# A change to a kernel

A Trainium2 kernel in raw Bass. Each change is traced through the code before it is run; then its result is given, and at the end why.

## The inputs

The reference program's inputs, by name, type and shape:

~~~text
L0_attn_a_x: float32 [4, 512, 128]
L0_attn_a_in_proj_w: float32 [256, 128]
L0_attn_a_conv_w: float32 [128, 8]
L0_attn_a_conv_b: float32 [128]
L0_attn_a_x_proj_w: float32 [40, 128]
L0_attn_a_dt_proj_w: float32 [128, 8]
L0_attn_a_dt_proj_b: float32 [128]
L0_attn_a_A_log: float32 [128, 16]
L0_attn_a_D_param: float32 [128]
L0_attn_a_out_proj_w: float32 [128, 128]
L0_attn_a_ln1_g: float32 [128]
L0_attn_a_ln1_b: float32 [128]
L0_attn_a_ln2_g: float32 [128]
L0_attn_a_ln2_b: float32 [128]
L0_attn_a_w1: float32 [512, 128]
L0_attn_a_b1: float32 [512]
L0_attn_a_w2: float32 [128, 512]
L0_attn_a_b2: float32 [128]
L0_attn_b_ln1_g: float32 [128]
L0_attn_b_ln1_b: float32 [128]
L0_attn_b_Wqkv: float32 [128, 384]
L0_attn_b_bqkv: float32 [384]
L0_attn_b_Wo: float32 [128, 128]
L0_attn_b_bo: float32 [128]
L0_attn_b_ln2_g: float32 [128]
L0_attn_b_ln2_b: float32 [128]
L0_attn_b_W1: float32 [128, 512]
L0_attn_b_b1: float32 [512]
L0_attn_b_W2: float32 [512, 128]
L0_attn_b_b2: float32 [128]
L0_ffn_gate_w: float32 [128, 24]
L0_ffn_gate_b: float32 [24]
L0_ffn_w1: float32 [24, 128, 512]
L0_ffn_b1: float32 [24, 512]
L0_ffn_w2: float32 [24, 512, 128]
L0_ffn_b2: float32 [24, 128]
~~~

## The kernel

This version passes the check below. Parts that the changes do not touch are left out, as marked.

~~~python
from contextlib import ExitStack
import numpy as np
import concourse.bass as bass
from concourse import mybir
P = 128
D = 128
NB = 4
T = 512
TT = T // P
NT = NB * TT
NS = 16
NCONV = 8
# ... lines 13 to 32 left out
LEAD = 4
# ... lines 34 to 40 left out
AX_X = mybir.AxisListType.X
class Core:
    def __init__(self, nc, ctx, io, out):
        self.nc, self.ctx, self.io, self.out = nc, ctx, io, out
        self.bank = ctx.enter_context(nc.psum_tensor("bank", [P, 8, T], F32))
        self.X = self.sb("X", [P, NT, D])
        self.rows0 = self.sb("rows0", [P, NT, ROW])
        self.XN = self.rows0[:, :, 0:D]
        self.UN = self.sb("UN", [P, NT, D])
        self.ident = self.sb("ident", [P, P])
        self.identb = self.sb("identb", [P, P], BF16)
        self.half = self.sb("half", [P, NT])
# ... lines 53 to 57 left out
        self.results = nc.dram_tensor("results", ((TOPK * NT + SLOT_TILES) * P, D), F32).ap()
        self.consts_in = self.sem("consts_in")
        self.work = self.sb("work", [P, 2 * NB, T])
        self.gate = self.sb("gate", [P, TOPK, NT])
# ... lines 62 to 70 left out
    def sem(self, name, ctx=None):
        return (ctx or self.ctx).enter_context(self.nc.semaphore(name))
    def tiles(self, k):
        return self.bank[:, k, :].rearrange("p (t n) -> p t n", n=P)
class Stage:
    def __init__(self, core, tag):
        self.core, self.tag, self.ctx = core, tag, ExitStack()
# ... lines 78 to 80 left out
    def sem(self, name):
        s = self.core.sem(f"{self.tag}_{name}", self.ctx)
        self.sems.append(s)
        return s
# ... lines 85 to 88 left out
    def part(self, tag):
# ... lines 90 to 106 left out
        self.st, self.tag = st, tag
    def sb(self, name, shape, dt=F32):
        return self.st.sb(f"{self.tag}_{name}", shape, dt)
    def sem(self, name):
        return self.st.sem(f"{self.tag}_{name}")
    def lead(self, name):
        return self.st.lead(f"{self.tag}_{name}")
class Norm:
    def __init__(self, st, name, of=None):
        self.again = of is not None
        self.stats = of.stats if of else st.sb(name + "_stats", [P, NT, 6])
        self.mv = of.mv if of else st.sb(name + "_mv", [P, NT, 2])
        self.ve = st.sb(name + "_ve", [P, NT])
        self.rs = st.sb(name + "_rs", [P, NT])
        self.negmean = st.sb(name + "_negmean", [P, NT])
        self.shift = st.sb(name + "_shift", [P, NT])
# ... lines 123 to 127 left out
        self.normed = st.sem(name + "_normed")
# ... lines 129 to 137 left out
def norm_apply(v, ln, src, dst, b):
    v.wait_ge(ln.mean_var_ready, b * TT + TT)
    v.wait_ge(ln.rstd_ready, b + 1)
    for i in range(b * TT, b * TT + TT):
        v.tensor_scalar(dst[:, i, :], src[:, i, :], ln.mv[:, i, 0:1], ln.rs[:, i:i + 1],
                        ALU.subtract, ALU.mult).then_inc(ln.normed, 1)
def norm_scalar(act, ln, src, dst, b):
    act.wait_ge(ln.shift_ready, b + 1)
    for i in range(b * TT, b * TT + TT):
        act.activation(dst[:, i, :], src[:, i, :], ACT.Identity, bias=ln.shift[:, i:i + 1],
                       scale=ln.rs[:, i:i + 1]).then_inc(ln.normed, 1)
# ... lines 149 to 162 left out
def combine(v, core, added, b, layer):
    tiles = range(b * TT, b * TT + TT)
    v.wait_ge(core.back_in[b], 16 * TOPK * layer)
    for k in range(TOPK):
        if k:
            v.wait_ge(added[0], b * TT + TT)
        for i in tiles:
            v.scalar_tensor_tensor(out=core.X[:, i, :], in0=core.back[k][:, i, :], scalar=core.gate[:, k, i:i + 1],
                                   in1=core.X[:, i, :], op0=ALU.mult, op1=ALU.add).then_inc(added[k], 1)
class Experts:
    def __init__(self, core, st, layer, ln_in, room):
        self.core, self.layer, self.ln_in = core, layer, ln_in
        st = self.st = st.part(f"e{layer}")
        sb, sem, lead = st.sb, st.sem, st.lead
# ... lines 177 to 181 left out
        self.numbers = sb("numbers", [P, TOPK, NT])
# ... lines 183 to 186 left out
        self.expert = sb("expert", [P, NT, TOPK])
        self.joined = sb("joined", [P, 2, NE])
        self.carry = sb("carry", [P, NB + 1, NE], BF16)
        self.slotf, self.slot = sb("slotf", [P, NT, TOPK]), sb("slot", [P, NT, TOPK], U32)
# ... lines 191 to 197 left out
        self.gdiff, self.gexp, self.gsum = (sb(n, [P, NT]) for n in ("gdiff", "gexp", "gsum"))
# ... lines 199 to 206 left out
        self.score, self.best, self.best_at = scratch(NT, NE), scratch(NT, 8), scratch(NT, 8, dt=U32)
# ... lines 208 to 260 left out
    def sync(self, sp):
        e, core = self, self.core
        sp.wait_ge(core.sent, 16 * TOPK * NT * e.layer)
# ... lines 264 to 275 left out
        for b in range(NB):
            for k in range(TOPK):
                sp.dma_start(core.back[k][:, b * TT:b * TT + TT, :],
                             results[:, k * NT + b * TT:k * NT + b * TT + TT, :]).then_inc(core.back_in[b], 16)
        if e.layer == 2:
            for b in range(NB):
                sp.wait_ge(e.added[1], b * TT + TT)
                sp.dma_start(core.out[b].rearrange("(t p) d -> p t d", p=P), core.X[:, b * TT:b * TT + TT, :])\
                    .then_inc(e.stored, 16)
            sp.wait_ge(e.stored, 16 * NB)
    def send(self, g, b, k):
# ... lines 287 to 291 left out
        if k == 0:
            g.wait_ge(e.ln_in.normed, b * TT + TT)
# ... lines 294 to 299 left out
        e, core = self, self.core
# ... lines 301 to 305 left out
    def copy(self, act, b):
# ... lines 307 to 309 left out
        act.activation(e.xT[:, b % 2, :], e.core.bank[:, e.T_BANK, :], ACT.Identity).then_inc(e.xT_ready, 1)
        act.activation(e.rows1[:, b * TT:b * TT + TT, 0:D], e.core.XN[:, b * TT:b * TT + TT, :],
                       ACT.Identity).then_inc(e.rows1_ready, 1)
    def scalar(self, act):
        e, core = self, self.core
# ... lines 315 to 376 left out
    def vector(self, v):
        e, core, X, XF = self, self.core, self.core.X, self.core.XN
# ... lines 379 to 388 left out
        v.tensor_tensor(e.tile_start[:], e.tile_end[:], e.ntile[:], ALU.subtract).then_inc(e.route_end, 1)
# ... lines 390 to 393 left out
        v.scalar_tensor_tensor(out=e.begun[:], in0=e.tile_start[:], scalar=number, in1=e.terms[:, 0, :],
                               op0=ALU.is_le, op1=ALU.subtract).then_inc(e.route_end, 1)
# ... lines 396 to 409 left out
        v.tensor_tensor(e.gdiff[:], e.best[:, :, 1], e.best[:, :, 0], ALU.subtract).then_inc(e.gdiff_ready, 1)
# ... lines 411 to 416 left out
        for j in range(SLOT_TILES + 3):
# ... lines 418 to 441 left out
            if 0 <= j - SKIP_AT < NT:
                v.tensor_tensor(X[:, j - SKIP_AT, :], X[:, j - SKIP_AT, :], XF[:, j - SKIP_AT, :], ALU.add)\
                    .then_inc(e.skip_added, 1)
        v.wait_ge(e.gate_step, 3)
        v.wait_ge(e.skip_added, NT)
# ... lines 447 to 450 left out
    def turn(self, pe, b):
        e, core = self, self.core
# ... lines 453 to 455 left out
        pe.wait_ge(e.ln_in.normed, b * TT + TT)
# ... lines 457 to 461 left out
        e, core = self, self.core
# ... lines 463 to 484 left out
        e, core = self, self.core
# ... lines 486 to 520 left out
def mamba(core, st):
    nc, io, bank, X = core.nc, core.io, core.bank, core.X
# ... lines 523 to 541 left out
    spare = core.UN[:].rearrange("p t d -> p (t d)")
# ... lines 543 to 547 left out
    sz_rows1, bc_xT, dx_tiles = st.sb("sz_rows1", [P, NT * ROW]), st.sb("bc_xT", [P, 2 * T]), st.sb("dx_tiles", [P, AHEAD * ROW + 2 * FB * P])
# ... lines 549 to 553 left out
    UN, UT = token_major(work[:, 0:NB, :]), work[:, NB:2 * NB, :]
    EXPV, RELU = work[:, 0:NB, :], work[:, NB:2 * NB, :]
    hc = core.UN[:].rearrange("p (b t) d -> p b (t d)", t=TT)
# ... lines 557 to 573 left out
    ln_x, ln_1, ln_2, ln_next = (Norm(st, n) for n in ("ln_x", "ln_1", "ln_2", "ln_next"))
# ... lines 575 to 587 left out
    with nc.Block() as block:
        W_LOADS = 12
        @block.sync
        def _(sp):
            for b in range(NB):
                sp.dma_start(X[:, b * TT:b * TT + TT, :], io["x"][b].rearrange("(t p) d -> p t d", p=P)).then_inc(x_in[b], 16)
# ... lines 594 to 627 left out
        def _(g):
# ... lines 629 to 632 left out
            for ln in (ln_x, ln_1):
                for b in range(NB):
                    norm_pool(g, core, ln, b)
            g.wait_ge(ln_x.normed, NT)
            g.wait_ge(w_in, 16 * W_LOADS)
            g.tensor_tensor(X[:], X[:], b2[:].unsqueeze(1).to_broadcast([P, NT, D]), ALU.add).then_inc(b2_added, 1)
# ... lines 639 to 651 left out
            for b in range(NB):
                g.tensor_tensor(X[:, b * TT:b * TT + TT, :], X[:, b * TT:b * TT + TT, :],
# ... lines 654 to 667 left out
        def _(act):
            st.set_leads(act)
            for b in range(NB):
                norm_scalar(act, ln_x, X, X1, b)
# ... lines 672 to 674 left out
            def turned(b):
                act.wait_ge(un_turned, b + 1)
                act.activation(UT[:, b, :], bank[:, b, :], ACT.Identity, bias=vec[:, LN1B:LN1B + 1],
                               scale=vec[:, LN1G:LN1G + 1]).then_inc(uT_ready, 1)
            def projected(b):
# ... lines 680 to 682 left out
                act.activation(xpad[:, NCONV - 1:], bank[:, 4, :], ACT.Identity).then_inc(xpad_ready, 1)
# ... lines 684 to 714 left out
            for k in range(NB * NS):
# ... lines 716 to 718 left out
                if on_pool(k + 2):
                    act.wait_ge(b_ready, LEAD + k + 3)
                    act.activation(dbx[3], bank[:, 4 + k % 2, :], ACT.Identity).then_inc(b_copied, 1)
                act.wait_ge(c_ready, LEAD + k + 1)
                act.wait_ge(hc_ready, LEAD + k - 1)
                act.activation(c_sb[:, k % 2, :], bank[:, 6 + k % 2, :], ACT.Identity).then_inc(c_copied, 1)
            def turned_xa(b):
                act.wait_ge(xa_turned, LEAD + b + 1)
                act.activation(UT2[:, b, :], bank[:, b, :], ACT.Identity, bias=vec[:, LN2B:LN2B + 1],
                               scale=vec[:, LN2G:LN2G + 1]).then_inc(xaT_ready, 1)
            act.wait_ge(proj_ready, NB)
            norm_scalar(act, ln_2, XA, UN2, 0)
            for b in range(1, NB):
                norm_scalar(act, ln_2, XA, UN2, b)
# ... lines 733 to 749 left out
        def _(v):
            for b in range(NB):
                v.wait_ge(x_in[b], 16)
                norm_stats(v, ln_x, X, b)
# ... lines 754 to 758 left out
            for b in range(NB):
                v.wait_ge(ln_x.normed, b * TT + TT)
                norm_stats(v, ln_1, X1, b)
                if b >= 1:
                    norm_apply(v, ln_1, X1, UN, b - 1)
            norm_apply(v, ln_1, X1, UN, NB - 1)
            def split(b):
# ... lines 766 to 770 left out
                v.tensor_tensor(rest[:], bank[0:96, 3, :], BC[:, b, :], ALU.subtract).then_inc(split_step, 1)
# ... lines 772 to 775 left out
                v.tensor_tensor(BC[64:96, b, :], rest[64:96, :], mid[64:96, :], ALU.subtract).then_inc(bc_split, 1)
# ... lines 777 to 789 left out
            v.scalar_tensor_tensor(out=EXPV, in0=DX[:], scalar=1.0, in1=EXPV,
                                   op0=ALU.subtract, op1=ALU.subtract).then_inc(delta_step, 1)
            v.wait_ge(delta_step, 1)
            v.wait_ge(relu_ready, LEAD + NB)
            v.tensor_tensor(RELU, RELU, EXPV, ALU.subtract).then_inc(delta_step, 1)
# ... lines 795 to 834 left out
            def finish(b):
                v.wait_ge(ffn_ready, LEAD + b + 1)
                v.tensor_tensor(X[:, b * TT:b * TT + TT, :], X[:, b * TT:b * TT + TT, :], core.tiles(b % 2),
                                ALU.add).then_inc(x_done, 1)
                v.wait_ge(x_done, LEAD + b + 1)
                norm_stats(v, ln_next, X, b)
            for b in range(NB):
# ... lines 842 to 844 left out
                norm_apply(v, ln_next, X, core.XN, b)
# ... lines 846 to 851 left out
        def _(pe):
            pe.wait_ge(w_in, 16 * W_LOADS)
            pe.wait_ge(core.consts_in, 16)
            def turn(b):
                pe.wait_ge(ln_1.normed, b * TT + TT)
                for t in range(TT):
                    tr = pe.transpose(core.tiles(b)[:, t, :], UN[:, b * TT + t, :], core.ident[:])
# ... lines 859 to 936 left out
            def turn_xa(b):
                pe.wait_ge(ln_2.normed, b * TT + TT)
# ... lines 939 to 971 left out
            e.grade(pe, 1)
            feed_forward(3, 1)
            e.rank(pe, 1)
            for b in range(2, NB):
                e.turn(pe, b)
                e.grade(pe, b)
                e.rank(pe, b)
            e.tensor(pe)
def attention(core, st):
    nc, io, bank, X = core.nc, core.io, core.bank, core.X
    UNITS = NB * NH // 4
    ROWS = 6 * HD
    Q_PARTS = ((0, 0, 0), (1, 1), (2,))
    K_PARTS = ((0, 1, 2), (0, 1), (0,))
    PLACED = len(Q_PARTS)
    SCALE = 1.0 / float(np.sqrt(HD))
    ROT = (7, 0)
    stacks = nc.dram_tensor("stacks", (2, NB, NH, ROWS, T), BF16).ap()
    vec = st.sb("vec", [P, 6])
    LN1G, LN1B, LN2G, LN2B, BQ, BK = range(6)
    wqkv = st.sb("wqkv", [P, 3 * D])
    bv = st.sb("bv", [P, D])
    rot = st.sb("rot", [P, P])
    turn_odd = st.sb("turn_odd", [P, 2, T])
    cos, sin = turn_odd[:, 0, :], turn_odd[:, 1, :]
    wo = st.sb("wo", [P, D])
    bo, b2 = st.sb("bo", [P, D]), st.sb("b2", [P, D])
    w1, b1 = st.sb("w1", [P, FF]), st.sb("b1", [P, FB])
    w2 = st.sb("w2", [P, FB, D])
    hide = st.sb("hide", [P, 2, 2, P], BF16)
    XB = core.XN
    v_tiles = st.sb("v_tiles", [P, AHEAD * ROW + 2 * FB * P])
    V = v_tiles[:, 0:NT * D].rearrange("p (t d) -> p t d", d=D)
    A = st.sb("A", [P, NT, D])
    turned = st.sb("turned", [P, 2, T])
    uT = [turned[:, p, :] for p in range(2)]
    front = st.sb("front", [P, 5 * T])
    qk = front[:, 3 * T:].rearrange("p (x n) -> p x n", n=T)
    tabs = st.sb("tabs", [P, NE * D])
    hT = [core.work[:, NB * p:NB * p + NB, :] for p in range(2)]
    ropes = A[:].rearrange("p (b t) d -> p b (t d)", t=TT)
    side, turnedqk = ([x[:, 2 * i:2 * i + 2, :] for x in (ropes, hT[1])] for i in range(2))
    va = [tabs[:, (4 + p) * T:(5 + p) * T].rearrange("p (t h c) -> p t h c", h=4, c=32) for p in range(2)]
    peak = [st.sb(f"peak{p}", [P, TT, 2, 2]) for p in range(2)]
    shift = [st.sb(f"shift{p}", [P, TT, 2, 64], BF16) for p in range(2)]
    low = [turned[:, 1, p * T // 2:(p + 1) * T // 2].bitcast(BF16) for p in range(2)]
    low_turned = bank[:, 6, 0:T // 2].bitcast(BF16)
    spread = st.sb("spread", [P, 4, P], BF16)
    UN = core.UN
    un_halves = UN[:].rearrange("p t d -> p (t d)").rearrange("p (k a n) -> p k a n", k=2, a=2)
    prob = [un_halves[:, 0], un_halves[:, 1], hT[1][:, 0:2, :], hT[1][:, 2:4, :], turn_odd[:]]
    token_major = lambda x: x.rearrange("p b (t d) -> p (b t) d", d=D)
    oT = turned[:, 0, :]
    rsum = st.sb("rsum", [P, TT, 4])
    aT = uT
    XA = V
    spaces = [tabs[:, 0:4 * T].bitcast(BF16).rearrange("p (s n) -> p s n", n=T), hT[0][:].rearrange("p f n -> p (f n)").bitcast(BF16)
              .rearrange("p (s n) -> p s n", n=T)]
    QS, KS = ([spaces[q // 2][:, 4 * (q % 2) + 2 * x:4 * (q % 2) + 2 * x + 2, :] for q in range(4)] for x in range(2))
    parts = [front[:, 0:3 * T].bitcast(BF16).rearrange("p (i n) -> p i n", n=T), hT[0][:].rearrange("p f n -> p (f n)").bitcast(BF16)
             .rearrange("p (i n) -> p i n", n=T)]
    part = [[[parts[p][:, 3 * x + i, :] for i in range(3)] for x in range(2)] for p in range(2)]
    qkv_in, rope_in, w_in = st.sem("qkv_in"), st.sem("rope_in"), st.sem("w_in")
    low_set, va_set = st.sem("low_set"), st.sem("va_set")
    ln_0, ln_2, ln_next = (Norm(st, n) for n in ("ln_0", "ln_2", "ln_next"))
    ln_1 = Norm(st, "ln_1", of=ln_0)
    added = [st.sem("first_added"), st.sem("second_added")]
    un_turned, uT_ready, q_ready, k_ready = map(st.lead, ("un_turned", "uT_ready", "q_ready", "k_ready"))
    qk_ready, rot_ready, v_ready, v_kept = map(st.lead, ("qk_ready", "rot_ready", "v_ready", "v_kept"))
    cos_ready, sin_ready, rope_ready = map(st.lead, ("cos_ready", "sin_ready", "rope_ready"))
    part_ready = [st.sem(f"part_ready{x}") for x in range(2)]
    part_out = [[st.sem(f"part_out{x}_{p}") for p in range(2)] for x in range(2)]
    unit_in = [st.sem(f"unit_in{q}") for q in range(4)]
    va_ready = st.lead("va_ready")
    peak_scored, peak_read = st.lead("peak_scored"), st.lead("peak_read")
    scored, exp_ready = map(st.lead, ("scored", "exp_ready"))
    shift_hi, shift_ready = st.lead("shift_hi"), st.lead("shift_ready")
    shift_turned, low_ready = st.lead("shift_turned"), st.lead("low_ready")
    av_done = [st.lead(f"av_done{n}") for n in range(3)]
    oT_ready, oT_turned, rsum_ready, a_ready = map(st.lead, ("oT_ready", "oT_turned", "rsum_ready", "a_ready"))
# ... lines 1052 to 1058 stand in the diff
    ACROSS, FIRST, LAST = (0, 1), 2, 4
    group = lambda a, n=ROWS: slice(64 * a, 64 * a + n)
    scores_of = lambda q, k: FIRST + 2 * ((q + k) % 2)
    def sweep(eng, prepare, step):
        prepare()
        for q in range(4):
            step(q, 0, q, 2, first=(q == 0))
        with eng.Fori(1, UNITS // 4 - 1) as i:
            for q in range(4):
                step(i * 4 + q, i, q, 2)
        for q in range(4):
            step(UNITS - 4 + q, UNITS // 4 - 1, q, min(2, 3 - q))
    def after(i, q, n):
        return i + (q + n) // 4, (q + n) % 4
    W_LOADS = 8
    UT = A[:].rearrange("p (b t) d -> p b (t d)", t=TT)
    plain = A[:].rearrange("p t d -> p (t d)")
    spare = UN[:].rearrange("p t d -> p (t d)")
    room = dict(scratch=spare, w1b=spare, rows1=front[:, 0:NT * ROW], xT=turn_odd[:].rearrange("p a n -> p (a n)"), b2all=tabs[:],
                xs=v_tiles[:, 0:AHEAD * ROW], hid=v_tiles[:, AHEAD * ROW:], ysb=plain[:, 0:4 * D], xsT=plain[:, 4 * D:6 * D])
    e = Experts(core, st, 2, ln_next, room)
    with nc.Block() as block:
        @block.sync
        def _(sp):
            for dst, name in ((vec, "vec_b"), (wqkv, "wqkv")):
                sp.dma_start(dst[:], io[name]).then_inc(qkv_in, 16)
            sp.dma_start(bv[:], io["bv"].partition_broadcast(P)).then_inc(qkv_in, 16)
            for dst, name in ((rot, "rot"), (cos, "cos"), (sin, "sin")):
                sp.dma_start(dst[:], io[name]).then_inc(rope_in, 16)
            for dst, name in ((hide, "hide"), (spread, "spread"),
                              (wo, "wo"), (w1, "b_w1"), (b1, "b_b1_t")):
                sp.dma_start(dst[:], io[name]).then_inc(w_in, 16)
            for dst, name in ((bo, "bo"), (b2, "b_b2")):
                sp.dma_start(dst[:], io[name].partition_broadcast(P)).then_inc(w_in, 16)
            sp.dma_start(w2[:], io["b_w2"].rearrange("(f p) n -> p f n", p=P)).then_inc(w_in, 16)
            e.load_tables(sp)
            placed = stacks.rearrange("x b h (d r) n -> x (b h d) r n", d=HD)
            def keep(b, p):
                for x, runs in ((0, Q_PARTS), (1, K_PARTS)):
                    sp.wait_ge(part_ready[x], b + 1)
                    r = 0
                    for run in runs:
                        n, i = len(run), 3 * x + run[0]
                        src = parts[p][:, i:i + n, :] if run[0] < run[-1] else parts[p][:, i, :].unsqueeze(1).to_broadcast([P, n, T])
                        sp.dma_start(placed[x, b * P:b * P + P, r:r + n, :], src).then_inc(part_out[x][p], 16)
                        r += n
            flat = stacks.rearrange("x b h r n -> x (b h) r n")
            def load(u, q):
                for x, S in ((0, QS), (1, KS)):
                    src = flat[x, bass.ds(u * 4, 4)].rearrange("(a s) r n -> a r s n", a=2)
                    for a in range(2):
                        sp.dma_start(S[q][64 * a:64 * a + ROWS, :, :], src[a]).then_inc(unit_in[q], 16)
            keep(0, 0)
            keep(1, 1)
            for x in range(2):
                sp.wait_ge(part_out[x][0], 16 * PLACED)
            load(0, 0)
            keep(2, 0)
            load(1, 1)
            keep(3, 1)
            for x in range(2):
                for p in range(2):
                    sp.wait_ge(part_out[x][p], 16 * PLACED * 2)
            load(2, 2)
            load(3, 3)
            with sp.Fori(0, UNITS // 4 - 1) as i:
                for q in range(4):
                    u = i * 4 + q
                    sp.wait_ge(scored, LEAD + STEPS * u + STEPS)
                    load(u + 4, q)
            sp.wait_ge(proj_ready, 1)
            e.load_bias(sp)
            e.sync(sp)
        @block.gpsimd
        def _(g):
            def times_cos(b):
                g.wait_ge(qk_ready, LEAD + 2 * b + 2)
                if b == 1:
                    g.wait_ge(added[1], NT)
                for x in range(2):
                    g.wait_ge(rope_ready, LEAD + 2 * b + x - 3)
                    g.tensor_tensor(side[b % 2][:, x, :], qk[:, x, :], cos[:], ALU.mult).then_inc(cos_ready, 1)
            norm_pool(g, core, ln_1, 0)
            norm_pool(g, core, ln_1, 1)
            norm_pool(g, core, ln_1, 2)
            g.wait_ge(rope_in, 16 * 3)
            times_cos(0)
            norm_pool(g, core, ln_1, 3)
            times_cos(1)
            norm_pool(g, core, ln_0, 0)
            norm_pool(g, core, ln_0, 1)
            times_cos(2)
            norm_pool(g, core, ln_0, 2)
            norm_pool(g, core, ln_0, 3)
            times_cos(3)
            for p in range(2):
                g.memset(shift[p][:], 0.0).then_inc(low_set, 1)
                g.memset(va[p][:], 0.0).then_inc(va_set, 1)
            g.wait_ge(va_set, 2)
            for p in range(2):
                g.memset(va[p][:, :, :, HD:HD + 1], 1.0).then_inc(va_set, 1)
            g.wait_ge(va_set, 4)
            g.wait_ge(v_kept, LEAD + NB)
            def values(u, p):
                tile0, col0 = u // 4 * TT, u % 4 * 32
                apart(g, core)
                g.tensor_copy(va[p][:, :, :, 0:HD],
                              V[:, bass.ds(tile0, TT), bass.ds(col0, 32)].rearrange("p t (h d) -> p t h d", d=HD))\
                    .then_inc(va_ready, 1)
            def add_bias(b):
                for B, bias in ((XB, bo), (X, b2)):
                    t = slice(b * TT, b * TT + TT)
                    g.tensor_tensor(B[:, t, :], B[:, t, :], bias[:].unsqueeze(1).to_broadcast([P, TT, D]), ALU.add)\
                        .then_inc(bias_added, 1)
            values(0, 0)
            values(1, 1)
            g.wait_ge(w_in, 16 * W_LOADS)
            def step(u, p, bias=None):
                if bias is not None:
                    add_bias(bias)
                g.wait_ge(av_done[2], LEAD + u + 1)
                values(u + 2, p)
            for u in range(NB):
                step(u, u % 2, bias=u)
            with g.Fori(2, UNITS // 2 - 1) as i:
                for p in range(2):
                    step(i * 2 + p, p)
            for b in range(NB):
                norm_pool(g, core, ln_2, b)
            g.wait_ge(bias_added, 2 * NB)
            for b in range(NB):
                g.tensor_tensor(X[:, b * TT:b * TT + TT, :], X[:, b * TT:b * TT + TT, :],
                                XA[:, b * TT:b * TT + TT, :], ALU.add).then_inc(xa_added, 1)
            norm_pool(g, core, ln_next, 0)
            norm_pool(g, core, ln_next, 1)
            e.send(g, 0, 0)
            norm_pool(g, core, ln_next, 2)
            e.send(g, 0, 1)
            e.send(g, 1, 0)
            norm_pool(g, core, ln_next, 3)
            e.send(g, 1, 1)
            for b in range(2, NB):
                for k in range(TOPK):
                    e.send(g, b, k)
            e.gpsimd(g)
        @block.scalar
        def _(act):
            st.set_leads(act)
            def keep_uT(b):
                act.wait_ge(un_turned, LEAD + b + 1)
                act.wait_ge(v_ready, LEAD + b - 1)
                act.activation(uT[b % 2][:], bank[:, b, :], ACT.Identity, bias=vec[:, LN1B:LN1B + 1],
                               scale=vec[:, LN1G:LN1G + 1]).then_inc(uT_ready, 1)
            def keep_qk(b):
                for x in range(2):
                    act.wait_ge((q_ready, k_ready)[x], LEAD + b + 1)
                    act.wait_ge(cos_ready, LEAD + 2 * b + x - 1)
# ... lines 1216 to 1251 stand in the diff
                act.activation(low[p][:], low_turned, ACT.Identity).then_inc(low_ready, 1)
            def keep_output(u):
                act.wait_ge(av_done[2], LEAD + u + 1)
                act.wait_ge(oT_turned, LEAD + u)
                act.activation(oT[:], bank[:, 7, :], ACT.Identity).then_inc(oT_ready, 1)
            def prepare():
                keep_shift(0, 0)
            def step(u, i, q, more, first=False):
                for k in range(STEPS):
                    act.wait_ge(scored, LEAD + STEPS * u + k + 1)
                    act.wait_ge(av_done[k // 2], LEAD + u)
                    f = scores_of(q, k)
                    act.activation(prob[k], bank[:, f:f + 2, :], ACT.Exp, scale=SCALE).then_inc(exp_ready, 1)
                    if k == 1 and not first:
                        keep_output(u - 1)
                if more:
                    keep_shift(u + 1, 1 - q % 2)
            sweep(act, prepare, step)
            keep_output(UNITS - 1)
            act.preload_act_table(ACT.Gelu)
            act.wait_ge(w_in, 16 * W_LOADS)
            for b in range(NB):
                act.wait_ge(at_turned, b + 1)
                if b >= 2:
                    act.wait_ge(proj_ready, b - 1)
                act.activation(aT[b % 2][:], bank[:, b, :], ACT.Identity).then_inc(aT_ready, 1)
            act.wait_ge(proj_ready, NB)
            def turned_xa(b):
                act.wait_ge(xa_turned, LEAD + b + 1)
                act.activation(UT[:, b, :], bank[:, b, :], ACT.Identity, bias=vec[:, LN2B:LN2B + 1],
                               scale=vec[:, LN2G:LN2G + 1]).then_inc(xaT_ready, 1)
            act.wait_ge(a_ready, LEAD + UNITS)
            norm_scalar(act, ln_2, XA, UN, 0)
            for b in range(1, NB):
                norm_scalar(act, ln_2, XA, UN, b)
                turned_xa(b - 1)
            def bend(b):
                act.wait_ge(ffn_ready, LEAD + b - 1)
                for f in range(FB):
                    act.wait_ge(h1_ready, LEAD + FB * b + f + 1)
                    act.activation(hT[b % 2][:, f, :], bank[:, 4 + f, :], ACT.Gelu,
                                   bias=b1[:, f:f + 1]).then_inc(h1_gelu, 1)
            bend(0)
            turned_xa(NB - 1)
            bend(1)
            bend(2)
            e.copy(act, 0)
            bend(3)
            for b in range(1, NB):
                e.copy(act, b)
            e.scalar(act)
        @block.vector
        def _(v):
            def join(b):
                combine(v, core, added, b, 1)
                v.wait_ge(added[1], b * TT + TT)
                norm_stats(v, ln_0, X, b)
            def times_sin(b):
                v.wait_ge(v_ready, LEAD + b + 1)
                v.tensor_tensor(V[:, b * TT:b * TT + TT, :], core.tiles(6),
                                bv[:].unsqueeze(1).to_broadcast([P, TT, D]), ALU.add).then_inc(v_kept, 1)
                for x in range(2):
                    v.wait_ge(rot_ready, LEAD + 2 * b + x + 1)
                    if b >= 2:
                        v.wait_ge(part_ready[x], b - 1)
                    v.tensor_tensor(turnedqk[b % 2][:, x, :], core.bank[:, ROT[x], :], sin[:], ALU.mult).then_inc(sin_ready, 1)
            def rotate(b):
                for x in range(2):
                    t, k = turnedqk[b % 2][:, x, :], 2 * b + x
# ... lines 1321 to 1333 stand in the diff
            v.wait_ge(rope_in, 16 * 3)
            times_sin(0)
# ... lines 1336 to 1344 stand in the diff
                w = (qt + 1) * P
                for a in range(2):
                    v.wait_ge(peak_scored, LEAD + NP * u + 2 * n + a + 1)
                    v.tensor_reduce(peak[p][:, qt, a, ss[0]:ss[-1] + 1],
                                    bank[:, ACROSS[a], 0:len(ss) * w].rearrange("p (j n) -> p j n", n=w),
                                    AX_X, ALU.max).then_inc(peak_read, 1)
            def split_peaks(u, p):
                v.wait_ge(peak_read, LEAD + NP * u + NP)
                apart(v, core)
                v.tensor_scalar(shift[p][:, :, :, 0:2], peak[p][:], -1.0, None, ALU.mult).then_inc(shift_hi, 1)
                v.wait_ge(shift_hi, LEAD + u + 1)
                apart(v, core)
                v.scalar_tensor_tensor(out=shift[p][:, :, :, 32:34], in0=peak[p][:], scalar=-1.0,
                                       in1=shift[p][:, :, :, 0:2], op0=ALU.mult, op1=ALU.subtract).then_inc(shift_ready, 1)
            def prepare():
                for n in range(len(PEAKS)):
                    read_peaks(0, 0, n)
                split_peaks(0, 0)
                for n in range(len(PEAKS)):
                    read_peaks(1, 1, n)
            def normalise(u):
                v.wait_ge(oT_turned, LEAD + u + 1)
                o = core.tiles(6).rearrange("p t (h c) -> p t h c", c=32)
                v.reciprocal(rsum[:], o[:, :, :, HD]).then_inc(rsum_ready, 1)
                v.wait_ge(rsum_ready, LEAD + u + 1)
                apart(v, core)
                v.tensor_tensor(A[:, bass.ds(u // 4 * TT, TT), bass.ds(u % 4 * 32, 32)]
                                .rearrange("p t (h d) -> p t h d", d=HD), o[:, :, :, 0:HD],
                                rsum[:].unsqueeze(3).to_broadcast([P, TT, 4, HD]), ALU.mult).then_inc(a_ready, 1)
            def step(u, i, q, more, first=False):
                p = q % 2
                if more > 1:
                    read_peaks(u + 2, p, 0)
                if more:
                    split_peaks(u + 1, 1 - p)
                if more > 1:
                    for n in range(1, 4):
                        read_peaks(u + 2, p, n)
                if not first:
                    normalise(u - 1)
                if more > 1:
                    for n in range(4, len(PEAKS)):
                        read_peaks(u + 2, p, n)
            sweep(v, prepare, step)
            normalise(UNITS - 1)
            e.number_rows(v)
            v.wait_ge(bias_added, 2 * NB)
            for b in range(NB):
                v.wait_ge(proj_ready, b + 1)
                v.tensor_tensor(XA[:, b * TT:b * TT + TT, :], core.tiles(4 + b), XB[:, b * TT:b * TT + TT, :],
                                ALU.add).then_inc(xa_ready, 1)
                v.wait_ge(xa_ready, b + 1)
                norm_stats(v, ln_2, XA, b)
            v.wait_ge(xa_added, NB)
            def finish(b):
                v.wait_ge(ffn_ready, LEAD + b + 1)
                v.tensor_tensor(X[:, b * TT:b * TT + TT, :], X[:, b * TT:b * TT + TT, :], core.tiles(b % 2),
                                ALU.add).then_inc(x_done, 1)
                v.wait_ge(x_done, LEAD + b + 1)
                norm_stats(v, ln_next, X, b)
            for b in range(NB):
                finish(b)
                if b >= 1:
                    e.choose(v, b - 1)
                norm_apply(v, ln_next, X, core.XN, b)
                if b >= 1:
                    e.locate(v, b - 1)
            e.choose(v, NB - 1)
            e.locate(v, NB - 1)
            e.vector(v)
        @block.tensor
        def _(pe):
            def turn_un(b):
                pe.wait_ge(ln_1.normed, b * TT + TT)
                for t in range(TT):
                    tr = pe.transpose(core.tiles(b)[:, t, :], UN[:, b * TT + t, :], core.ident[:])
                tr.then_inc(un_turned, 1)
            turn_un(0)
            for b in range(NB):
                pe.wait_ge(uT_ready, LEAD + b + 1)
# ... lines 1425 to 1565 left out
            def turn_xa(b):
                pe.wait_ge(ln_2.normed, b * TT + TT)
                for t in range(TT):
                    tr = pe.transpose(core.tiles(b)[:, t, :], UN[:, b * TT + t, :], core.ident[:])
# ... lines 1570 to 1610 left out
        core = Core(nc, ctx, io, out)
        st = Stage(core, "m")
# ... lines 1613 to 1615 left out
        st = Stage(core, "t")
        with st.ctx:
            attention(core, st)
def constants():
# ... lines 1620 to 1635 left out
    return dict(cos=np.cos(angle), sin=np.sin(angle), rot=np.kron(np.eye(NH, dtype=np.float32), swap),
# ... lines 1637 to 1641 left out
                numbers=(P * np.arange(TOPK * NT)[None, :] + np.arange(P)[:, None]).astype(np.float32),
                partition=np.arange(P, dtype=np.float32)[:, None],
                spare=(P * (TOPK * NT + np.arange(SLOT_TILES))[None, :] + np.arange(P)[:, None]).astype(np.float32),
# ... lines 1645 to 1663 left out
def kernel(**inputs):
# ... lines 1665 to 1668 left out
    io = {k: nc.dram_tensor(f"in_{k}", v.shape, mybir.dt.from_np(v.dtype), kind="ExternalInput").ap()
# ... lines 1670 to 1674 left out
~~~

## The check

Each version is built for the chip and then run in the instruction-level simulator with its race detector on. The run must end, and the outputs must be finite and agree with the reference within bounds. A version can fail by a data race, a semaphore race, a deadlock, NaN or inf, wrong values, a read of memory that it has not written, or a refusal by the build. The simulator fills memory that was never written with NaN and refuses most reads of bytes that still belong to an earlier tile. The race detector takes semaphore waits and drains, with what follows from them, as order. Queue order serves between TensorE's matmuls and transposes, except in the row-tile case below; on another engine it does not order a compute instruction's write after an earlier compute instruction's read, whatever the distance. It also counts as data races, when nothing orders them, two engines on one PSUM bank and 32-partition quadrant, reads included; two matmuls from different row tiles of one tiling mode into one bank and quadrant; and two Pool instructions in which different Q7 cores both read or both write the same 16 partitions, the cores being counted from each operand's start partition. A wait on an engine's compute instruction covers its earlier compute instructions. Most reads of SBUF or PSUM bytes last written under another tensor's name are refused, padding included.

## Change 1, to the kernel above

~~~diff
--- before.py
+++ after.py
@@ -1052,7 +1052,7 @@
     at_turned, aT_ready, proj_ready, xa_ready, xa_added = map(st.sem, ("at_turned", "aT_ready", "proj_ready", "xa_ready", "xa_added"))
     xa_turned, xaT_ready, h1_ready, h1_gelu = map(st.lead, ("xa_turned", "xaT_ready", "h1_ready", "h1_gelu"))
     ffn_ready, x_done, bias_added = st.lead("ffn_ready"), st.lead("x_done"), st.sem("bias_added")
-    part_copied, rest_ready = st.sem("part_copied"), st.sem("rest_ready")
+    part_copied, rest_ready = [st.sem(f"part_copied{n}") for n in range(2)], st.sem("rest_ready")
     PEAKS = [(3, (0,)), (3, (1,)), (2, (0,)), (2, (1,)), (1, (0, 1)), (0, (0, 1))]
     NP = 2 * len(PEAKS)
     STEPS = 5
@@ -1216,36 +1216,36 @@
                     act.wait_ge(rot_ready, LEAD + 2 * b + x - 1)
                     act.activation(qk[:, x, :], bank[:, 4 + x, :], ACT.Identity,
                                    bias=vec[:, BQ + x:BQ + x + 1]).then_inc(qk_ready, 1)
-            def keep_parts(b):
+            def keep_parts(b, n):
                 for x in range(2):
                     k = 2 * b + x
-                    act.wait_ge(rope_ready, LEAD + k + 1)
-                    if b >= 2:
-                        act.wait_ge(part_out[x][b % 2], 16 * PLACED)
-                    act.activation(part[b % 2][x][0], turnedqk[b % 2][:, x, :], ACT.Identity).then_inc(part_copied, 1)
-                    act.wait_ge(rest_ready, k + 1)
-                    act.activation(part[b % 2][x][1], turnedqk[b % 2][:, x, :], ACT.Identity).then_inc(part_copied, 1)
+                    if n == 0:
+                        act.wait_ge(rope_ready, LEAD + k + 1)
+                        if b >= 2:
+                            act.wait_ge(part_out[x][b % 2], 16 * PLACED)
+                    else:
+                        act.wait_ge(rest_ready, k + 1)
+                    act.activation(part[b % 2][x][n], turnedqk[b % 2][:, x, :], ACT.Identity).then_inc(part_copied[n], 1)
             norm_scalar(act, ln_1, X, UN, 0)
-            norm_scalar(act, ln_1, X, UN, 1)
             act.wait_ge(qkv_in, 16 * 3)
             keep_uT(0)
+            norm_scalar(act, ln_1, X, UN, 1)
             keep_qk(0)
             norm_scalar(act, ln_1, X, UN, 2)
             keep_uT(1)
             keep_qk(1)
+            keep_parts(0, 0)
             norm_scalar(act, ln_1, X, UN, 3)
-            keep_parts(0)
-            keep_uT(2)
-            keep_qk(2)
-            keep_parts(1)
-            norm_scalar(act, ln_0, X, XB, 0)
-            keep_uT(3)
-            keep_qk(3)
-            norm_scalar(act, ln_0, X, XB, 1)
-            keep_parts(2)
-            norm_scalar(act, ln_0, X, XB, 2)
-            keep_parts(3)
-            norm_scalar(act, ln_0, X, XB, 3)
+            keep_parts(0, 1)
+            for b in range(2, NB):
+                keep_uT(b)
+                keep_qk(b)
+                keep_parts(b - 1, 0)
+                keep_parts(b - 1, 1)
+            keep_parts(NB - 1, 0)
+            keep_parts(NB - 1, 1)
+            for b in range(NB):
+                norm_scalar(act, ln_0, X, XB, b)
             act.preload_act_table(ACT.Exp)
             def keep_shift(u, p):
                 act.wait_ge(shift_turned, LEAD + u + 1)
@@ -1321,13 +1321,16 @@
                     v.wait_ge(sin_ready, LEAD + k + 1)
                     v.wait_ge(cos_ready, LEAD + k + 1)
                     v.tensor_tensor(t, t, side[b % 2][:, x, :], ALU.add).then_inc(rope_ready, 1)
-            def take_apart(b):
+            def take_first(b):
                 for x in range(2):
-                    t, k = turnedqk[b % 2][:, x, :], 2 * b + x
-                    v.wait_ge(part_copied, 2 * k + 1)
+                    t = turnedqk[b % 2][:, x, :]
+                    v.wait_ge(part_copied[0], 2 * b + x + 1)
                     v.tensor_tensor(t, t, part[b % 2][x][0], ALU.subtract).then_inc(rest_ready, 1)
-                    v.wait_ge(part_copied, 2 * k + 2)
-                    v.tensor_tensor(part[b % 2][x][2], t, part[b % 2][x][1], ALU.subtract).then_inc(part_ready[x], 1)
+            def take_second(b):
+                for x in range(2):
+                    v.wait_ge(part_copied[1], 2 * b + x + 1)
+                    v.tensor_tensor(part[b % 2][x][2], turnedqk[b % 2][:, x, :], part[b % 2][x][1],
+                                    ALU.subtract).then_inc(part_ready[x], 1)
             for b in range(NB):
                 join(b)
             v.wait_ge(qkv_in, 16 * 3)
@@ -1336,9 +1339,11 @@
             rotate(0)
             for b in range(1, NB):
                 times_sin(b)
-                take_apart(b - 1)
+                take_first(b - 1)
                 rotate(b)
-            take_apart(NB - 1)
+                take_second(b - 1)
+            take_first(NB - 1)
+            take_second(NB - 1)
             v.wait_ge(low_set, 2)
             def read_peaks(u, p, n):
                 qt, ss = PEAKS[n]
~~~

### Trace

1. Hunks in order.
- Hunk 1: semaphore `part_copied` becomes two semaphores, one per part index n.
- Hunk 2: the scalar queue. `keep_parts` splits by n and touches `part[b%2][x][n]`, `turnedqk`, `rope_ready`, `rest_ready`, `part_out`. `norm_scalar(ln_1, 1)` moves behind `keep_uT(0)`. `norm_scalar(ln_1, 3)` moves between the two halves of `keep_parts(0)`. All four `norm_scalar(act, ln_0, X, XB, b)` now stand at the end.
- Hunk 3: `take_apart` splits into `take_first` and `take_second`.
- Hunk 4: on the vector queue the order per trip is `times_sin(b)`, `take_first(b-1)`, `rotate(b)`, `take_second(b-1)`.

2. Counts of the split semaphores. `part_copied[0]` rises once per (b, x) in order b=0 x=0, b=0 x=1, b=1 x=0, and so on, up to 8. `take_first(b)` waits for `2 * b + x + 1`: 1, 2 at b=0; 3, 4 at b=1; 7, 8 at b=3. `part_copied[1]` has the same numbering and `take_second` uses the same values. `rest_ready` rises in the order of `take_first`, and `act.wait_ge(rest_ready, k + 1)` asks for 1, 2, ..., 8. Each semaphore has increments from one engine only. The counts agree.

3. Does the first half deadlock? `keep_parts(0, 0)` needs `rope_ready` LEAD+1 and LEAD+2, before `norm_scalar(ln_1, 3)` has run. `rotate(0)` needs `cos_ready` LEAD+2 and `sin_ready` LEAD+2. `keep_qk(1)`, earlier on the scalar queue in both versions, already waits `cos_ready` up to LEAD+2 and `rot_ready` up to LEAD+2, so neither depends on the fourth normalisation. `times_sin(0)` further needs `v_ready` LEAD+1, from `keep_uT(0)`. The half goes through.

4. `take_first(0)` stands behind `times_sin(1)`, which needs `rot_ready` LEAD+4. The tensor lines are left out. In the old order `keep_parts(0)` also stood before `keep_uT(2)` and waited for a `take_apart(0)` behind `times_sin(1)`, so that rotation cannot need anything from `keep_uT(2)`. It could need normalisation 3; that comes after `keep_parts(0, 0)`, which is free by step 3. `rotate(1)` needs `times_cos(1)`, with `qk_ready` LEAD+4 from `keep_qk(1)`. `take_second(0)` needs `keep_parts(0, 1)`, which needs only `rest_ready` 2. No cycle is found.

5. Middle trip, b=2. Scalar: `keep_uT(2)`, `keep_qk(2)` (waits `cos_ready` LEAD+3 and LEAD+4, `rot_ready` LEAD+3 and LEAD+4), then `keep_parts(1, 0)` on `rope_ready` LEAD+3 and LEAD+4, all from `rotate(1)`. Vector: `times_sin(2)` waits `part_ready[x]` >= 1, from `take_second(0)`, already issued. Then `take_first(1)` wants `part_copied[0]` 3 and 4. The last trip, `keep_parts(3, *)` with `take_first(3)` and `take_second(3)`, pairs the same way.

6. Data of the split. `times_sin(2)` overwrites `turnedqk[0]`, which `keep_parts(0, 1)` reads. `take_second(0)` waited for `part_copied[1]`, and `part_ready` is waited for, so that read is over. `take_second` reads what `take_first` wrote on the same engine; the chain `rest_ready`, scalar copy, `part_copied[1]` makes it ordered. `keep_parts(2, 0)` overwrites `part[0]` after `part_out[x][0]` reaches 48, three DMAs of 16; the n=1 write comes after that wait on the same queue, and `take_second(2)` comes behind its increment. `keep` on the sync queue waits for `part_ready[x]`, whose increment covers parts 0, 1 and 2. These close.

7. `norm_scalar(ln_1, 1)` behind `keep_uT(0)` writes UN tiles 4 to 7. `keep_uT(0)` needs the turn of UN tiles 0 to 3 only, written by the first normalisation. If the tensor queue turns block 1 before its q and k products, block 1 is normalised before `keep_qk(0)`, so the products are not held up.

8. Now the moved ln_0 writes. They read X and write XB, that is `core.XN`. Who else touches those bytes? Pool does, in `add_bias(b)`: `for B, bias in ((XB, bo), (X, b2))`, with `g.tensor_tensor(B[:, t, :], B[:, t, :], ...)`. It reads and rewrites XB, and rewrites X. No `ln_0.normed` wait stands there, so the order must come through other semaphores.

9. Block 0. `step(0, 0, bias=0)` calls `add_bias(0)` before its own `g.wait_ge(av_done[2], LEAD + u + 1)`. Pool waits up to that point: `rope_in`; `qk_ready` LEAD+8 and `rope_ready` LEAD+4 (in `times_cos(3)`); `added[1]`; `va_set` 4; `v_kept` LEAD+4; `w_in`. The calls of `norm_pool(g, core, ln_0, 3)` and earlier precede the normalisation and feed its shift. In the old order, `norm_scalar(ln_0, X, XB, 0)` stood before `keep_uT(3)`. Then `uT_ready` LEAD+4, `v_ready` LEAD+4 and `v_kept` LEAD+4 carried the order to Pool, since a wait on an engine's compute instruction covers its earlier compute instructions.

10. In the new order, the last scalar instruction that Pool's waits cover is `keep_qk(3)`, through `qk_ready` LEAD+8; `v_kept` covers `keep_uT(3)`, which is earlier. Behind it come `keep_parts(2, 0)`, `keep_parts(2, 1)`, `keep_parts(3, 0)`, `keep_parts(3, 1)` and only then `norm_scalar(ln_0, X, XB, 0)`. So nothing orders the scalar write of `XB[:, 0:4, :]` with Pool's read and write of the same tiles, nor the scalar read of `X[:, 0:4, :]` with Pool's `X += b2`.

11. Can another route save it? `w_in` comes from loads on the sync queue. The printed waits in front of those loads are none. `v_kept`'s final increment stands at the front of `times_sin(3)`, before `take_first(2)`, so it does not carry any later scalar work. `apart(g, core)` in `values` has its body left out; it takes only an engine and the core, is also called on the vector engine inside loops, and nothing printed ties it to ln_0. The Trainium skill ("The Big Picture") says the engines run in parallel and synchronise only through semaphores.

12. Blocks 1 to 3. `add_bias(1)` comes after `av_done[2]` LEAD+1, which needs the exponentials of unit 0, later on the scalar queue than all four ln_0 normalisations. Those blocks are ordered; only block 0 is exposed.

13. Weighing. The split of the parts closes in counts, data and progress. The fault is block 0 of `add_bias` against `norm_scalar(ln_0, X, XB, 0)`: the chain over `v_kept` no longer covers it. The detector judges by order, so it should be reported on any schedule, ahead of any wrong value it may cause. The forecast is a data race on XB and X tiles 0 to 3 between Pool and the scalar engine, the remaining doubt being the unseen helper bodies.

Verdict before the run: it fails with a data race (chance of passing: 8 in 100).

### Result

The version failed with a data race.

~~~text
RaceCondition: Single-core race (core 0)
READ(X) without proper synchronization with prior op WRITE(X) which is Pool instruction #295, but this READ is only synchronized with Pool instructions through #285.
Prior Instruction I-9837 :  PL TensorTensor out=[dt.float32@X_set:[[2048, 128], [1, 512]]] in=[dt.float32@X_set:[[2048, 128], [1, 512]], dt.float32@t_b2_set:[[128, 128], [0, 4], [1, 128]]] op=AluOpType.add  update:S[t_bias_added]++1
Current Instruction I-10519 : ACT Activation wait:S[t_ln_0_shift_ready]>=1 out=[dt.float32@rows0_set:[[2064, 128], [1, 128]]] in=[dt.float32@X_set:[[2048, 128], [1, 128]], dt.float32@t_ln_0_shift_set:[[16, 128], [1, 1]], dt.float32@t_ln_0_rs_set:[[16, 128], [1, 1]], 0] func=ActivationFunctionType.Identity  update:S[t_ln_0_normed]++1
~~~

## Trying a fix

Steps 8 to 11 found it. I-9837 is Pool's `X += b2` in `add_bias(0)`, Pool #295; I-10519 is the moved ln_0 normalisation, covered only through #285. Pool must wait for `ln_0.normed` before either bias addition, which keeps the moved lines.

~~~diff
--- before.py
+++ after.py
@@ -1167,4 +1167,5 @@
                     .then_inc(va_ready, 1)
             def add_bias(b):
+                g.wait_ge(ln_0.normed, b * TT + TT)
                 for B, bias in ((XB, bo), (X, b2)):
                     t = slice(b * TT, b * TT + TT)
~~~

Each block adds TT to `ln_0.normed`, so the waits ask for 4, 8, 12 and 16 and order both the XB write and the X read before Pool. All Pool work that these normalisations need, `times_cos(3)` and the four `norm_pool` calls, stands earlier, so no cycle appears. Later increments come from the same scalar queue. The remaining risk is a second race, hidden by the first, in the split of the parts or the left-out tensor lines. Chance of passing: 88 in 100.

The patched version passed the check.

The run confirms that `g.wait_ge(ln_0.normed, b * TT + TT)` removes the race and closes no cycle under the check; the patched version was not run on a chip. It cures both buffers, XB and X, and keeps every line of the change. Pool's first bias addition, and what follows it on that queue, now waits for a normalisation that the change moved later. The waits of blocks 1 to 3 were not tested alone.

## Why change 1 failed

The rule comes from the message and from the Trainium skill's page "The Big Picture": engines run in parallel, and only semaphores order them. Before the change, the wait for `qk_ready` at `LEAD + 8` in `times_cos(3)` carried that order to Pool, and so did `v_kept` by way of left-out tensor lines, because the block 0 normalisation stood before `keep_uT(3)` and `keep_qk(3)`.

A chip could be harmed (not run): the normalisation could read X with `b2` already added, and the late scalar write to XB could erase the added `bo`.

The trace in hindsight. The forecast was right, and by the real cause. Steps 8 to 10 decided it, and they hold. The reported pair is the X pair of step 10; the XB pair of the same step was not reported, but is equally unordered by the printed lines.

Steps 4 and 7 argued around omitted tensor lines, and step 11 set `apart` aside with its body unseen. The message settles the last for this pair, since the race stands despite it. Step 12 also leans on left-out tensor lines, and the run does not test it, because the patched version waits in every block. Its pass shows no deadlock under the check from splitting the parts or moving the ln_1 normalisations.

To carry over. When a block is moved later on one engine's queue, list every engine, its own included, that writes what the block reads or writes, or reads what the block writes, and every other engine that touches, even by a read, a PSUM bank and 32-partition quadrant that the block touches, and on TensorE or Pool also the block's own engine for the row-tile and Q7-core cases that the check names, and recompute the last instruction of that queue which their waits cover; an instruction that used to follow the block may now precede it, and a wait on it then no longer covers the block.
